# A change to a kernel

A Trainium2 kernel in Tile for eight cores. Each change is traced through the code before it is run; then its result is given, and at the end why.

## The inputs

From the reference program:

~~~python
kernel_name = 'mk_early_fusion_d1_tok_img1024_r4_d7e3c1'
~~~

The reference program's inputs, by name, type and shape, before any split over the cores:

~~~text
x: bfloat16 [32, 3, 96, 96]
txt: bfloat16 [32, 77, 256]
L0_tok_W_lin: bfloat16 [256, 768]
L0_tok_b_lin: bfloat16 [256]
L0_tok_class_token: bfloat16 [1, 1, 256]
L0_tok_position_embeddings: bfloat16 [1, 37, 256]
L0_attn_Wq: bfloat16 [256, 256]
L0_attn_Wk: bfloat16 [256, 256]
L0_attn_Wv: bfloat16 [256, 256]
L0_attn_Wo: bfloat16 [256, 256]
L0_ffn_gate_w: bfloat16 [8, 256]
L0_ffn_expert_w: bfloat16 [8, 256, 256]
~~~

## The kernel

This version passes the check below.

~~~python
import numpy as np
import ml_dtypes
import concourse.bass as bass
import concourse.tile as tile
from concourse import mybir
from concourse.libnrt import PhysicalAddress, get_dma_mask_from_physical, logical_to_physical_core_id
BF = mybir.dt.bfloat16
F32 = mybir.dt.float32
ALU = mybir.AluOpType
AF = mybir.ActivationFunctionType
AX = mybir.AxisListType
ALL = ("core_a", "core_b", "hbm")
def input_shard_spec():
    return {
        "x": (ALL, None, None, None),
        "txt": (ALL, None, None),
        "L0_ffn_expert_w": (ALL, None, None),
    }
def _consts():
    ident = np.eye(128, dtype=np.float32)
    s39 = np.zeros((128, 128), np.float32)
    stx = np.zeros((128, 2, 128), np.float32)
    for i in range(2):
        for p in range(37):
            s39[p, i * 64 + p] = 1
        s39[37, i * 64 + 1 : i * 64 + 37] = 1
        s39[38, i * 64] = 1
    for i in range(2):
        for s in range(27):
            stx[s, i, i * 64 + 37 + s] = 1
    ones2 = np.zeros((128, 2), np.float32)
    ones2[:64, 0] = 1
    ones2[64:, 1] = 1
    mf = np.zeros((128, 4), np.float32)
    for p in range(128):
        mf[p, 1 + 2 * ((p // 16) % 2)] = 1
    return np.concatenate([ident, s39, stx.reshape(128, 256), ones2, mf], 1)
def kernel(tc, ins, outs):
    nc = tc.nc
    x, txt = ins["x"], ins["txt"]
    wl, bl = ins["L0_tok_W_lin"], ins["L0_tok_b_lin"]
    cls, pos = ins["L0_tok_class_token"], ins["L0_tok_position_embeddings"]
    wq, wk, wv, wo = (ins["L0_attn_W" + n] for n in "qkvo")
    gw, ew = ins["L0_ffn_gate_w"], ins["L0_ffn_expert_w"]
    out = outs[0]
    cb_np = _consts()
    NCB = cb_np.shape[1]
    cb_d = nc.inline_tensor(cb_np.astype(ml_dtypes.bfloat16))
    PE, DV, AC, PO, SP = nc.tensor, nc.vector, nc.scalar, nc.gpsimd, nc.sync
    EPS = 1e-5
    PT_ = PhysicalAddress
    with tc.sbuf_pool(name="sb", bufs=1) as sb, \
         tc.sbuf_pool(name="sm", bufs=4) as sm, \
         tc.sbuf_pool(name="ym", bufs=6) as ymp, \
         tc.psum_pool(name="ph", bufs=1) as ph, \
         tc.psum_pool(name="pw", bufs=5) as pw:
        lab = [sb.tile([128, 8, 256], BF, name=f"lab{t}") for t in range(2)]
        lcd = sb.tile([100, 8, 2, 256], BF, name="lcd")
        eT = sb.tile([128, 8, 512], BF, name="eT")
        with tc.collective(replica_groups=[list(range(8))],
                           shared_outs=[lab[0][:], lab[1][:], lcd[:], eT[:]], sems=4) as cc:
            s_e, s_cd, s_a, s_b = cc.sems
            xt = sb.tile([128, 4, 64, 16], BF, name="xt")
            xt32 = xt[:].bitcast(F32)
            wl_s = sb.tile([128, 2, 2, 1024], BF, name="wl_s")
            wl32 = wl_s[:].bitcast(F32)
            DV.memset(wl32[:, :, :, 384:512], 0.0)
            DV.memset(xt32[:, :, 0:1, :], 0.0)
            DV.memset(xt32[:, :, 37:64, :], 0.0)
            DV.memset(xt32[32:64, :, 1:37, :], 0.0)
            cb = sb.tile([128, NCB], BF, name="cb")
            AC.dma_start(cb[:], cb_d[:, :])
            SP.dma_start(wl_s[:, :, 0, 0:768], wl.rearrange("(t p) f -> p t f", p=128))
            mh = sb.tile([128, 1], F32, name="mh")
            for c in range(3):
                eng = (SP, AC, PO)[c]
                for b in range(4):
                    eng.dma_start(
                        xt[c * 16 : c * 16 + 16, b, 1:37, :].rearrange("p (a w) x -> p a (w x)", a=6),
                        x[b, c].rearrange("(a y) w -> y a w", y=16))
            PO.memset(mh[:], -0.5)
            ew_s = sb.tile([128, 2, 256], BF, name="ew_s")
            SP.dma_start(ew_s[:], ew[0].rearrange("(t p) c -> p t c", p=128))
            tb = sb.tile([100, 2, 256], BF, name="tb")
            for i in range(2):
                SP.dma_start(tb[50 * i : 50 * i + 50], txt.rearrange("(t i) s d -> i s t d", i=2)[i, 27:77])
            gs = sb.tile([8, 256], BF, name="gs")
            PO.dma_start(gs[:], gw[:, :])
            ta = sb.tile([27, 4, 256], BF, name="ta")
            PO.dma_start(ta[:], txt[:, 0:27, :].rearrange("b s d -> s b d"))
            pb = sb.tile([39, 256], BF, name="pb")
            AC.dma_start(pb[0:37, :], pos[0])
            SP.dma_start(pb[37:38, :], bl.rearrange("(o d) -> o d", o=1))
            AC.dma_start(pb[38:39, :], cls[0])
            wsb = {}
            for n, w_ in (("k", wk), ("q", wq), ("v", wv), ("o", wo)):
                wsb[n] = sb.tile([128, 2, 256], BF, name="w" + n)
                SP.dma_start(wsb[n][:], w_.rearrange("(t p) e -> p t e", p=128))
            ident = cb[:, 0:128]
            ones2 = cb[:, 512:514]
            mf = cb[:, 514:518].bitcast(F32)
            vb = sb.tile([128, 2, 2, 8, 34], BF, name="vb")
            PO.memset(vb[:], 0.0)
            PO.tensor_copy(vb[:, :, :, :, 32:34].rearrange("p t i j o -> p (t i j) o"),
                           ones2.unsqueeze(1).to_broadcast([128, 32, 2]))
            idf = sb.tile([128, 128], F32, name="idf")
            PO.tensor_copy(idf[:], ident)
            wT = sb.tile([128, 8, 2, 128], BF, name="wT")
            for t in range(2):
                DV.tensor_copy(wl_s[:, t, 1, 0:760], wl_s[:, t, 0, 8:768])
            wl_v = wl_s[:].rearrange("p t h (f x) -> p t (h f) x", x=16)
            for g in range(4):
                tp = pw.tile([128, 2, 2, 128], BF, name="tp", tag="w")
                for j in range(2):
                    for t in range(2):
                        PE.transpose(tp[:, j, t, :], wl_v[:, t, :, 2 * g + j], ident)
                (AC.copy if g % 2 else DV.tensor_copy)(wT[:, 2 * g : 2 * g + 2], tp[:])
            for b in range(4):
                DV.tensor_copy(xt[64:128, b, 1:37, 0:8], xt[0:64, b, 1:37, 8:16])
            H = [ph.tile([128, 256], F32, name=f"H{t}") for t in range(2)]
            for t in range(2):
                for j in range(8):
                    PE.matmul(H[t][:], xt[:, 2 * t : 2 * t + 2, :, j].rearrange("p i s -> p (i s)"),
                              wT[:, j].rearrange("p t d -> p (t d)"), start=(j == 0), stop=False, skip_group_check=True)
                for i in range(2):
                    PE.matmul(H[t][:], cb[0:27, 256 + 128 * i : 384 + 128 * i], ta[:, 2 * t + i, :], start=False, stop=False, skip_group_check=True)
                PE.matmul(H[t][:], cb[0:39, 128:256], pb[:], start=False, stop=True, skip_group_check=True)
            gT = sb.tile([128, 2, 8], F32, name="gT")
            tg = pw.tile([128, 2, 8], BF, name="tg", tag="w")
            for c in range(2):
                PE.transpose(tg[:, c, :], gs[:, c * 128 : c * 128 + 128], ident[:8, :8])
            DV.tensor_copy(gT[:], tg[:])
            eo = sb.tile([128, 2, 2, 128], BF, name="eo")
            tpe = pw.tile([128, 2, 2, 128], BF, name="tpe", tag="w")
            for c in range(2):
                for t in range(2):
                    PE.transpose(tpe[:, c, t, :], ew_s[:, t, c * 128 : c * 128 + 128], ident)
            AC.mul(eo[:], tpe[:], 0.5)
            inc = cc.remote_dma_broadcast_einops(eT[:], eo[:].rearrange("p c t d -> p (c t d)"),
                                                 remote_sem=s_e, repeat="R p f -> S p R f")
            cc.wait_inc(s_e, inc, acquire=[eT[:]])
            def stats(src, T):
                st = sm.tile([128, 6], F32, name="st")
                mv = sm.tile([128, 2], F32, name="mv")
                rs = sm.tile([128, 1], F32, name="rs")
                DV.bn_stats(st[:T], src)
                DV.bn_aggr(mv[:T], st[:T])
                ve = sm.tile([128, 1], F32, name="ve")
                PO.tensor_scalar(ve[:T], mv[:T, 1:2], EPS, None, ALU.add)
                PO.tensor_tensor(rs[:T], ve[:T], mh[:T], ALU.pow)
                return mv, rs
            km = sb.tile([128, 2, 2, 2, 2, 64], BF, name="km")
            qs = sb.tile([128, 2, 2, 128], BF, name="qs")
            for t in range(2):
                mv, rs = stats(H[t][:], 128)
                xh = sm.tile([128, 256], BF, name="xh")
                DV.tensor_scalar(xh[:], H[t][:], mv[:, 0:1], rs[:], ALU.subtract, ALU.mult)
                tpx = pw.tile([128, 2, 128], BF, name="tpx", tag="w")
                for c in range(2):
                    PE.transpose(tpx[:, c, :], xh[:, c * 128 : c * 128 + 128], ident)
                xD = sb.tile([128, 2, 128], BF, name=f"xD{t}")
                AC.copy(xD[:], tpx[:])
                kp = pw.tile([128, 2, 128], F32, name="kp", tag="w")
                qp = pw.tile([128, 2, 128], F32, name="qp", tag="w")
                vp = pw.tile([128, 2, 8, 16], F32, name="vp", tag="w")
                for n, dst in (("k", kp), ("q", qp)):
                    for e in range(2):
                        for c in range(2):
                            PE.matmul(dst[:, e, :], wsb[n][:, c, e * 128 : e * 128 + 128], xD[:, c, :],
                                      start=(c == 0), stop=(c == 1), skip_group_check=True)
                kv = kp[:].rearrange("p e (i k) -> p e i k", i=2)
                DV.tensor_scalar(km[:, t, :, :, 0, :], kv, mf[:, 0:1], None, ALU.mult)
                AC.activation(km[:, t, :, :, 1, :], kv, AF.Copy, scale=mf[:, 1:2])
                AC.copy(qs[:, t], qp[:])
                for o in range(2):
                    for i in range(2):
                        for c in range(2):
                            PE.matmul(vp[64 * o : 64 * o + 64, i], xD[:, c, 64 * i : 64 * i + 64],
                                      wsb["v"][:, c, :].rearrange("p (j o d) -> p o j d", o=2, d=16)[:, o],
                                      start=(c == 0 and i == 0), stop=(c == 1 and i == 1), skip_group_check=True)
                for o in range(2):
                    (DV.tensor_copy, AC.copy)[o](
                        vb[64 * o : 64 * o + 64, t, :, :, 16 * o : 16 * o + 16].rearrange("p i j d -> p (i j) d"),
                        vp[64 * o : 64 * o + 64].rearrange("p i j d -> p (i j) d"))
            Pt = sb.tile([128, 4, 4, 128], BF, name="Pt")
            S = []
            for r in range(4):
                S.append(pw.tile([128, 2, 2, 2, 64], F32, name="S", tag="w"))
            for t in range(2):
                for e in range(2):
                    for r in range(4):
                        for i in range(2):
                            rows = slice(32 * r, 32 * r + 32)
                            PE.matmul(S[r][64 * i : 64 * i + 64, t, e],
                                      qs[rows, t, e, 64 * i : 64 * i + 64],
                                      km[rows, t, e, i].rearrange("p o k -> p (o k)"),
                                      start=(t == 0 and e == 0), stop=False, skip_group_check=True)
            for r in range(4):
                nm = sm.tile([128, 8], BF, name="nm")
                sv = S[r][:].rearrange("p t e o k -> p (t e o) k")
                with nc.allow_low_precision(reason="row max rounded to bf16"):
                    DV.tensor_reduce(nm[:], sv, axis=AX.X, op=ALU.max, negate=True)
                PE.matmul(sv, ident, nm[:].unsqueeze(2).to_broadcast([128, 8, 64]), start=False, stop=True, skip_group_check=True)
                pr = sm.tile([128, 4, 128], BF, name="pr")
                AC.activation(pr[:].rearrange("p a b -> p (a b)"), S[r][:].rearrange("p t e o k -> p (t e o k)"), AF.Exp, scale=0.25)
                tp = pw.tile([128, 4, 128], BF, name="tpp", tag="w")
                for a in range(4):
                    PE.transpose(tp[:, a, :], pr[:, a, :], ident)
                (DV.tensor_copy if r < 2 else AC.copy)(Pt[:, r], tp[:])
            for t in range(2):
                cp = pw.tile([128, 2, 4, 34], F32, name="cp", tag="w")
                for e in range(2):
                    for r in range(4):
                        for i in range(2):
                            PE.matmul(cp[64 * i : 64 * i + 64, e, r, :], Pt[:, r, 2 * t + e, 64 * i : 64 * i + 64],
                                      vb[:, t, i, 4 * e + r, :], start=(e == 0 and r == 0), stop=True, skip_group_check=True)
                rd = sm.tile([128, 8, 2], F32, name="rd")
                cv = cp[:].rearrange("p e r d -> p (e r) d")
                DV.reciprocal(rd[:], cv[:, :, 32:34])
                cn = sm.tile([128, 256], BF, name="cn")
                DV.tensor_tensor(cn[:].rearrange("p (j o d) -> p j o d", j=8, o=2),
                                 cv[:, :, 0:32].rearrange("p j (o d) -> p j o d", o=2),
                                 rd[:].unsqueeze(3).to_broadcast([128, 8, 2, 16]), ALU.mult)
                tpc = pw.tile([128, 2, 128], BF, name="tpc", tag="w")
                for c in range(2):
                    PE.transpose(tpc[:, c, :], cn[:, c * 128 : c * 128 + 128], ident)
                cT = sb.tile([128, 2, 128], BF, name=f"cT{t}")
                AC.copy(cT[:], tpc[:])
                for e in range(2):
                    PE.matmul(H[t][:], cT[:, e, :], wsb["o"][:, e, :], start=False, stop=(e == 1), skip_group_check=True)
            def moe(src, T, acc, nm, dst):
                mv, rs = stats(src, T)
                nrs = sm.tile([128, 1], F32, name="nrs")
                PO.tensor_scalar(nrs[:T], rs[:T], -0.5, None, ALU.mult)
                hc = sm.tile([128, 256], F32, name="hc")
                DV.tensor_scalar(hc[:T], src, mv[:T, 0:1], None, ALU.subtract)
                tpx = pw.tile([128, 2, 128], F32, name="tpm", tag="w")
                for c in range(2):
                    PE.transpose(tpx[:, c, :T], hc[:T, c * 128 : c * 128 + 128], idf[:T, :T])
                xT = sm.tile([128, 2, 128], BF, name="xT")
                xTf = sm.tile([128, 2, 128], F32, name="xTf")
                DV.tensor_copy(xTf[:, :, :T], tpx[:, :, :T])
                AC.copy(xT[:, :, :T], tpx[:, :, :T])
                lg = pw.tile([128, 8], F32, name="lg", tag="w")
                for c in range(2):
                    PE.matmul(lg[:T], xTf[:, c, :T], gT[:, c, :], start=(c == 0), stop=(c == 1))
                top = sm.tile([128, 8], F32, name="top")
                DV.max(top[:T], lg[:T])
                nt = sm.tile([128, 1], F32, name="nt")
                DV.tensor_scalar(nt[:T], top[:T, 0:1], top[:T, 1:2], nrs[:T], ALU.add, ALU.mult)
                th = sm.tile([128, 8], F32, name="th")
                AC.activation(th[:T], lg[:T], AF.Tanh, bias=nt[:T], scale=rs[:T])
                mk = sm.tile([128, 8], F32, name="mk")
                DV.tensor_scalar(mk[:T], lg[:T], top[:T, 1:2], rs[:T], ALU.is_ge, ALU.mult)
                we = sm.tile([128, 8], F32, name="we")
                DV.scalar_tensor_tensor(we[:T], th[:T], 1.0, mk[:T], ALU.add, ALU.mult)
                for q in range(4):
                    ep = pw.tile([128, 2, 256], F32, name="ep", tag="w")
                    for c in range(2):
                        PE.matmul(ep[:T], xT[:, c, :T], eT[:, 2 * q : 2 * q + 2, 256 * c : 256 * c + 256],
                                  start=(c == 0), stop=(c == 1))
                    ye = ymp.tile([128, 2, 256], BF, name="ye")
                    if q % 2 == 0:
                        DV.tensor_tensor(ye[:T], ep[:T], we[:T, 2 * q : 2 * q + 2].unsqueeze(2).to_broadcast([T, 2, 256]), ALU.mult)
                    else:
                        for a in range(2):
                            w1 = we[:T, 2 * q + a : 2 * q + a + 1]
                            if q == 3 and a == 0:
                                DV.tensor_scalar(ye[:T, a, :], ep[:T, a, :], w1, None, ALU.mult)
                            else:
                                AC.activation(ye[:T, a, :], ep[:T, a, :], AF.Copy, scale=w1)
                    for a in range(2):
                        PE.matmul(acc[:T], ident[:T, :T], ye[:T, a, :], start=False, stop=(q == 3 and a == 1), skip_group_check=True)
                DV.tensor_copy(dst, acc[:T])
            for t in range(2):
                acc = ph.tile([128, 256], F32, name="acc", tag="acc")
                PE.matmul(acc[:100], ident[:100, :100], tb[:, t, :], start=True, stop=False, skip_group_check=True)
                moe(tb[:, t, :], 100, acc, f"c{t}", lcd[:, 0, t, :])
            for t in range(2):
                moe(H[t][:], 128, H[t], f"b{t}", lab[t][:, 0, :])
            o5 = out.rearrange("(r t i) s d -> t i s r d", t=2, i=2)
            o4 = out.rearrange("(r i) s d -> i s r d", i=2)
            PA = {}
            def arms(engines, rank0, others):
                for arm in tc.SwitchCoreId(engines):
                    lg_ = arm.logical
                    rank = lg_ % 8
                    base = lg_ - rank
                    phys = [logical_to_physical_core_id(base % 128 + k, arm.node_id_4, trn_type="TRN2") for k in range(8)]
                    assert phys[rank] == arm.pa.phys
                    if rank == 0:
                        tot = sum(bin(get_dma_mask_from_physical(phys[k], phys[0])).count("1") for k in range(1, 8))
                        rank0(tot)
                    else:
                        tgt = PT_.from_phys(phys[0], node_id=arm.node_id_4)
                        mask = get_dma_mask_from_physical(phys[rank], phys[0])
                        others(rank, dict(pid=tgt.pnc, routing_id=tgt.rid, dma_engine_mask=mask))
            def r0_cd(tot):
                cc.wait_entry_barrier(synchronizes=[lcd[:]])
                cc.wait_inc(s_cd, tot, acquire=[lcd[:]])
                for i in range(2):
                    SP.dma_start(o4[i, 64:114], lcd[50 * i : 50 * i + 50].rearrange("p r t d -> p (r t) d"))
            def rk_cd(rank, kw):
                cc.remote_dma(lcd[:, rank].rearrange("p t d -> p (t d)"), lcd[:, 0].rearrange("p t d -> p (t d)"), remote_sem=s_cd, **kw)
            def r0_ab(tot):
                for t, s_ in ((0, s_a), (1, s_b)):
                    cc.wait_inc(s_, tot, acquire=[lab[t][:]])
                    for i in range(2):
                        SP.dma_start(o5[t, i, 0:64], lab[t][64 * i : 64 * i + 64])
            def rk_ab(rank, kw):
                for t, s_ in ((0, s_a), (1, s_b)):
                    cc.remote_dma(lab[t][:, rank], lab[t][:, 0], remote_sem=s_, **kw)
            ENG = [mybir.EngineType.Pool, mybir.EngineType.SP]
            arms(ENG, r0_cd, rk_cd)
            arms(ENG, r0_ab, rk_ab)
~~~

## The check

Each version is built for the chip and then run in the instruction-level simulator with its race detector on. The run must end, and the outputs must be finite and agree with the reference within bounds. A version can fail by a data race, a semaphore race, a deadlock, NaN or inf, wrong values, a read of memory that it has not written, or a refusal by the build. The simulator fills memory that was never written with NaN and refuses most reads of bytes that still belong to an earlier tile. Tile gives a tile its slot at its first write; tiles of one tag take their slots in the order in which the code first writes them, while other ready work may be reordered; a deadlock over slots is found when the kernel is built. The race detector takes semaphore waits and drains, with what follows from them, as order. Queue order serves between TensorE's matmuls and transposes, except in the row-tile case below; on another engine it does not order a compute instruction's write after an earlier compute instruction's read, whatever the distance. It also counts as data races, when nothing orders them, two engines on one PSUM bank and 32-partition quadrant, reads included; two matmuls from different row tiles of one tiling mode into one bank and quadrant; and two Pool instructions in which different Q7 cores both read or both write the same 16 partitions, the cores being counted from each operand's start partition. A wait on an engine's compute instruction covers its earlier compute instructions. Most reads of SBUF or PSUM bytes last written under another tensor's name are refused, padding included.

## Change 1, to the kernel above

~~~diff
--- before.py
+++ after.py
@@ -53,7 +53,7 @@
          tc.sbuf_pool(name="sm", bufs=4) as sm, \
          tc.sbuf_pool(name="ym", bufs=6) as ymp, \
          tc.psum_pool(name="ph", bufs=1) as ph, \
-         tc.psum_pool(name="pw", bufs=5) as pw:
+         tc.psum_pool(name="pw", bufs=6) as pw:
         lab = [sb.tile([128, 8, 256], BF, name=f"lab{t}") for t in range(2)]
         lcd = sb.tile([100, 8, 2, 256], BF, name="lcd")
         eT = sb.tile([128, 8, 512], BF, name="eT")
@@ -62,222 +62,356 @@
             s_e, s_cd, s_a, s_b = cc.sems
             xt = sb.tile([128, 4, 64, 16], BF, name="xt")
             xt32 = xt[:].bitcast(F32)
-            wl_s = sb.tile([128, 2, 2, 1024], BF, name="wl_s")
-            wl32 = wl_s[:].bitcast(F32)
-            DV.memset(wl32[:, :, :, 384:512], 0.0)
-            DV.memset(xt32[:, :, 0:1, :], 0.0)
-            DV.memset(xt32[:, :, 37:64, :], 0.0)
-            DV.memset(xt32[32:64, :, 1:37, :], 0.0)
+            wl_s = [sb.tile([128, 2, 64, 16], BF, name=f"wl{t}") for t in range(2)]
+            zz = sb.tile([128, 512], BF, name="zz")
+            dm = sb.tile([128, 1], F32, name="dm")
+            mh = sb.tile([128, 1], F32, name="mh")
             cb = sb.tile([128, NCB], BF, name="cb")
-            AC.dma_start(cb[:], cb_d[:, :])
-            SP.dma_start(wl_s[:, :, 0, 0:768], wl.rearrange("(t p) f -> p t f", p=128))
-            mh = sb.tile([128, 1], F32, name="mh")
-            for c in range(3):
-                eng = (SP, AC, PO)[c]
-                for b in range(4):
-                    eng.dma_start(
-                        xt[c * 16 : c * 16 + 16, b, 1:37, :].rearrange("p (a w) x -> p a (w x)", a=6),
-                        x[b, c].rearrange("(a y) w -> y a w", y=16))
-            PO.memset(mh[:], -0.5)
             ew_s = sb.tile([128, 2, 256], BF, name="ew_s")
-            SP.dma_start(ew_s[:], ew[0].rearrange("(t p) c -> p t c", p=128))
             tb = sb.tile([100, 2, 256], BF, name="tb")
-            for i in range(2):
-                SP.dma_start(tb[50 * i : 50 * i + 50], txt.rearrange("(t i) s d -> i s t d", i=2)[i, 27:77])
             gs = sb.tile([8, 256], BF, name="gs")
-            PO.dma_start(gs[:], gw[:, :])
             ta = sb.tile([27, 4, 256], BF, name="ta")
-            PO.dma_start(ta[:], txt[:, 0:27, :].rearrange("b s d -> s b d"))
             pb = sb.tile([39, 256], BF, name="pb")
-            AC.dma_start(pb[0:37, :], pos[0])
-            SP.dma_start(pb[37:38, :], bl.rearrange("(o d) -> o d", o=1))
-            AC.dma_start(pb[38:39, :], cls[0])
-            wsb = {}
-            for n, w_ in (("k", wk), ("q", wq), ("v", wv), ("o", wo)):
-                wsb[n] = sb.tile([128, 2, 256], BF, name="w" + n)
-                SP.dma_start(wsb[n][:], w_.rearrange("(t p) e -> p t e", p=128))
+            wsb = {n: sb.tile([128, 2, 256], BF, name="w" + n) for n in "kqvo"}
+            vb = sb.tile([128, 2, 2, 8, 34], BF, name="vb")
+            wT = sb.tile([128, 8, 2, 128], BF, name="wT")
+            gT = sb.tile([128, 2, 8], BF, name="gT")
+            eo = sb.tile([128, 2, 2, 128], BF, name="eo")
+            km = sb.tile([128, 2, 2, 2, 2, 64], BF, name="km")
+            qs = sb.tile([128, 2, 2, 128], BF, name="qs")
+            xD = [sb.tile([128, 2, 128], BF, name=f"xD{t}") for t in range(2)]
+            cT = [sb.tile([128, 2, 128], BF, name=f"cT{t}") for t in range(2)]
+            Pt = sb.tile([128, 4, 4, 128], BF, name="Pt")
+            H = [ph.tile([128, 256], F32, name=f"H{t}") for t in range(2)]
             ident = cb[:, 0:128]
             ones2 = cb[:, 512:514]
             mf = cb[:, 514:518].bitcast(F32)
-            vb = sb.tile([128, 2, 2, 8, 34], BF, name="vb")
-            PO.memset(vb[:], 0.0)
-            PO.tensor_copy(vb[:, :, :, :, 32:34].rearrange("p t i j o -> p (t i j) o"),
-                           ones2.unsqueeze(1).to_broadcast([128, 32, 2]))
-            idf = sb.tile([128, 128], F32, name="idf")
-            PO.tensor_copy(idf[:], ident)
-            wT = sb.tile([128, 8, 2, 128], BF, name="wT")
-            for t in range(2):
-                DV.tensor_copy(wl_s[:, t, 1, 0:760], wl_s[:, t, 0, 8:768])
-            wl_v = wl_s[:].rearrange("p t h (f x) -> p t (h f) x", x=16)
-            for g in range(4):
-                tp = pw.tile([128, 2, 2, 128], BF, name="tp", tag="w")
-                for j in range(2):
+            def wtile(shape, dt, name):
+                return pw.tile(shape, dt, name=name, tag="w")
+            def ldx(eng, c, b):
+                eng.dma_start(
+                    xt[c * 16 : c * 16 + 16, b, 1:37, :].rearrange("p (a w) x -> p a (w x)", a=6),
+                    x[b, c].rearrange("(a y) w -> y a w", y=16))
+            with tc.manual_schedule():
+                DV.memset(zz[:].bitcast(F32), 0.0)
+                DV.memset(dm[:], 0.0)
+                DV.memset(xt32[32:64, :, 1:37, 0:4], 0.0)
+                for t in range(2):
+                    for h in range(2):
+                        DV.memset(wl_s[t][:].bitcast(F32)[:, h, 48:64, 0:4], 0.0)
+                for b in range(4):
+                    DV.memset(xt32[:, b, 0:1, 0:4], 0.0)
+                    DV.memset(xt32[:, b, 37:64, 0:4], 0.0)
+                for t in range(2):
+                    SP.dma_start(wl_s[t][:, 0, 0:48, :].rearrange("p f x -> p (f x)"), wl[t * 128 : t * 128 + 128, :])
+                AC.dma_start(cb[:], cb_d[:, :])
+                AC.dma_start(ew_s[:], ew[0].rearrange("(t p) c -> p t c", p=128))
+                for b in range(4):
+                    ldx(SP, 0, b)
+                for b in range(4):
+                    ldx(PO, 1, b)
+                ldx(AC, 2, 0)
+                ldx(AC, 2, 1)
+                ldx(PO, 2, 2)
+                ldx(PO, 2, 3)
+                for i in range(2):
+                    SP.dma_start(tb[50 * i : 50 * i + 50], txt.rearrange("(t i) s d -> i s t d", i=2)[i, 27:77])
+                SP.dma_start(gs[:], gw[:, :])
+                AC.dma_start(pb[0:37, :], pos[0])
+                SP.dma_start(ta[:], txt[:, 0:27, :].rearrange("b s d -> s b d"))
+                SP.dma_start(pb[37:38, :], bl.rearrange("(o d) -> o d", o=1))
+                SP.dma_start(pb[38:39, :], cls[0])
+                for n, w_ in (("k", wk), ("q", wq), ("v", wv), ("o", wo)):
+                    SP.dma_start(wsb[n][:], w_.rearrange("(t p) e -> p t e", p=128))
+                PO.memset(mh[:], -0.5)
+                PO.memset(vb[:], 0.0)
+                PO.tensor_copy(vb[:, :, :, :, 32:34].rearrange("p t i j o -> p (t i j) o"),
+                               ones2.unsqueeze(1).to_broadcast([128, 32, 2]))
+                warm = wtile([128, 512], F32, "warm")
+                for k in range(7):
+                    PE.matmul(warm[:], zz[:, 0:128], zz[:], start=True, stop=True)
+                AC.activation(dm[:], dm[:], AF.Exp)
+                for t in range(2):
+                    DV.tensor_copy(wl_s[t][:, 1, 0:48, 0:8], wl_s[t][:, 0, 0:48, 8:16])
+                def wtr(g, ev):
+                    tp = wtile([128, 2, 2, 128], BF, "tp")
+                    for j in range(2):
+                        for t in range(2):
+                            PE.transpose(tp[:, j, t, :], wl_s[t][:].rearrange("p h f x -> p (h f) x")[:, :, 2 * g + j], ident)
+                    ev(wT[:, 2 * g : 2 * g + 2], tp[:])
+                def xcp(b):
+                    DV.tensor_copy(xt[64:112, b, 1:37, 0:8], xt[0:48, b, 1:37, 8:16])
+                wtr(0, DV.tensor_copy)
+                wtr(1, AC.copy)
+                tpe = wtile([128, 2, 2, 128], BF, "tpe")
+                for c in range(2):
                     for t in range(2):
-                        PE.transpose(tp[:, j, t, :], wl_v[:, t, :, 2 * g + j], ident)
-                (AC.copy if g % 2 else DV.tensor_copy)(wT[:, 2 * g : 2 * g + 2], tp[:])
-            for b in range(4):
-                DV.tensor_copy(xt[64:128, b, 1:37, 0:8], xt[0:64, b, 1:37, 8:16])
-            H = [ph.tile([128, 256], F32, name=f"H{t}") for t in range(2)]
-            for t in range(2):
-                for j in range(8):
-                    PE.matmul(H[t][:], xt[:, 2 * t : 2 * t + 2, :, j].rearrange("p i s -> p (i s)"),
-                              wT[:, j].rearrange("p t d -> p (t d)"), start=(j == 0), stop=False, skip_group_check=True)
-                for i in range(2):
-                    PE.matmul(H[t][:], cb[0:27, 256 + 128 * i : 384 + 128 * i], ta[:, 2 * t + i, :], start=False, stop=False, skip_group_check=True)
-                PE.matmul(H[t][:], cb[0:39, 128:256], pb[:], start=False, stop=True, skip_group_check=True)
-            gT = sb.tile([128, 2, 8], F32, name="gT")
-            tg = pw.tile([128, 2, 8], BF, name="tg", tag="w")
-            for c in range(2):
-                PE.transpose(tg[:, c, :], gs[:, c * 128 : c * 128 + 128], ident[:8, :8])
-            DV.tensor_copy(gT[:], tg[:])
-            eo = sb.tile([128, 2, 2, 128], BF, name="eo")
-            tpe = pw.tile([128, 2, 2, 128], BF, name="tpe", tag="w")
-            for c in range(2):
-                for t in range(2):
-                    PE.transpose(tpe[:, c, t, :], ew_s[:, t, c * 128 : c * 128 + 128], ident)
-            AC.mul(eo[:], tpe[:], 0.5)
-            inc = cc.remote_dma_broadcast_einops(eT[:], eo[:].rearrange("p c t d -> p (c t d)"),
-                                                 remote_sem=s_e, repeat="R p f -> S p R f")
-            cc.wait_inc(s_e, inc, acquire=[eT[:]])
-            def stats(src, T):
-                st = sm.tile([128, 6], F32, name="st")
-                mv = sm.tile([128, 2], F32, name="mv")
-                rs = sm.tile([128, 1], F32, name="rs")
-                DV.bn_stats(st[:T], src)
-                DV.bn_aggr(mv[:T], st[:T])
-                ve = sm.tile([128, 1], F32, name="ve")
-                PO.tensor_scalar(ve[:T], mv[:T, 1:2], EPS, None, ALU.add)
-                PO.tensor_tensor(rs[:T], ve[:T], mh[:T], ALU.pow)
-                return mv, rs
-            km = sb.tile([128, 2, 2, 2, 2, 64], BF, name="km")
-            qs = sb.tile([128, 2, 2, 128], BF, name="qs")
-            for t in range(2):
-                mv, rs = stats(H[t][:], 128)
-                xh = sm.tile([128, 256], BF, name="xh")
-                DV.tensor_scalar(xh[:], H[t][:], mv[:, 0:1], rs[:], ALU.subtract, ALU.mult)
-                tpx = pw.tile([128, 2, 128], BF, name="tpx", tag="w")
-                for c in range(2):
-                    PE.transpose(tpx[:, c, :], xh[:, c * 128 : c * 128 + 128], ident)
-                xD = sb.tile([128, 2, 128], BF, name=f"xD{t}")
-                AC.copy(xD[:], tpx[:])
-                kp = pw.tile([128, 2, 128], F32, name="kp", tag="w")
-                qp = pw.tile([128, 2, 128], F32, name="qp", tag="w")
-                vp = pw.tile([128, 2, 8, 16], F32, name="vp", tag="w")
-                for n, dst in (("k", kp), ("q", qp)):
-                    for e in range(2):
+                        PE.transpose(tpe[:, c, t, :], ew_s[:, t, c * 128 : c * 128 + 128], ident)
+                AC.mul(eo[:], tpe[:], 0.5)
+                wtr(2, DV.tensor_copy)
+                xcp(0)
+                xcp(1)
+                wtr(3, DV.tensor_copy)
+                xcp(2)
+                xcp(3)
+                inc = cc.remote_dma_broadcast_einops(eT[:], eo[:].rearrange("p c t d -> p (c t d)"),
+                                                     remote_sem=s_e, repeat="R p f -> S p R f")
+                cc.wait_inc(s_e, inc, acquire=[eT[:]])
+                def embed(t):
+                    for j in range(8):
+                        PE.matmul(H[t][:], xt[0:112, 2 * t : 2 * t + 2, :, j].rearrange("p i s -> p (i s)"),
+                                  wT[0:112, j].rearrange("p t d -> p (t d)"), start=(j == 0), stop=False, skip_group_check=True)
+                    for i in range(2):
+                        PE.matmul(H[t][:], cb[0:27, 256 + 128 * i : 384 + 128 * i], ta[:, 2 * t + i, :], start=False, stop=False, skip_group_check=True)
+                    PE.matmul(H[t][:], cb[0:39, 128:256], pb[:], start=False, stop=True, skip_group_check=True)
+                class Z:
+                    pass
+                def stats(z, src, T):
+                    z.src, z.T = src, T
+                    st = sm.tile([128, 6], F32, name="st")
+                    z.mv = sm.tile([128, 2], F32, name="mv")
+                    DV.bn_stats(st[:T], src)
+                    DV.bn_aggr(z.mv[:T], st[:T])
+                def rstd(z):
+                    T = z.T
+                    ve = sm.tile([128, 1], F32, name="ve")
+                    z.rs = sm.tile([128, 1], F32, name="rs")
+                    PO.tensor_scalar(ve[:T], z.mv[:T, 1:2], EPS, None, ALU.add)
+                    PO.tensor_tensor(z.rs[:T], ve[:T], mh[:T], ALU.pow)
+                def hi(z):
+                    T = z.T
+                    z.hi = sm.tile([128, 256], BF, name="hi")
+                    DV.tensor_scalar(z.hi[:T], z.src, z.mv[:T, 0:1], None, ALU.subtract)
+                def lo(z):
+                    T = z.T
+                    z.lo = sm.tile([128, 256], BF, name="lo")
+                    DV.scalar_tensor_tensor(z.lo[:T], z.src, z.mv[:T, 0:1], z.hi[:T], ALU.subtract, ALU.subtract)
+                def tr(src, T, dst, ev):
+                    tp = wtile([128, 2, 128], BF, "tpx")
+                    for c in range(2):
+                        PE.transpose(tp[:, c, :T], src[:T, c * 128 : c * 128 + 128], ident[:T, :T])
+                    ev(dst[:, :, :T], tp[:, :, :T])
+                def tr_hi(z):
+                    z.xT = sm.tile([128, 2, 128], BF, name="xT")
+                    tr(z.hi, z.T, z.xT, AC.copy)
+                def tr_lo(z):
+                    z.xL = sm.tile([128, 2, 128], BF, name="xL")
+                    tr(z.lo, z.T, z.xL, DV.tensor_copy)
+                def logits(z):
+                    z.lg = wtile([128, 8], F32, "lg")
+                    n = 0
+                    for s_ in (z.xT, z.xL):
                         for c in range(2):
-                            PE.matmul(dst[:, e, :], wsb[n][:, c, e * 128 : e * 128 + 128], xD[:, c, :],
-                                      start=(c == 0), stop=(c == 1), skip_group_check=True)
-                kv = kp[:].rearrange("p e (i k) -> p e i k", i=2)
-                DV.tensor_scalar(km[:, t, :, :, 0, :], kv, mf[:, 0:1], None, ALU.mult)
-                AC.activation(km[:, t, :, :, 1, :], kv, AF.Copy, scale=mf[:, 1:2])
-                AC.copy(qs[:, t], qp[:])
-                for o in range(2):
-                    for i in range(2):
-                        for c in range(2):
-                            PE.matmul(vp[64 * o : 64 * o + 64, i], xD[:, c, 64 * i : 64 * i + 64],
-                                      wsb["v"][:, c, :].rearrange("p (j o d) -> p o j d", o=2, d=16)[:, o],
-                                      start=(c == 0 and i == 0), stop=(c == 1 and i == 1), skip_group_check=True)
-                for o in range(2):
-                    (DV.tensor_copy, AC.copy)[o](
-                        vb[64 * o : 64 * o + 64, t, :, :, 16 * o : 16 * o + 16].rearrange("p i j d -> p (i j) d"),
-                        vp[64 * o : 64 * o + 64].rearrange("p i j d -> p (i j) d"))
-            Pt = sb.tile([128, 4, 4, 128], BF, name="Pt")
-            S = []
-            for r in range(4):
-                S.append(pw.tile([128, 2, 2, 2, 64], F32, name="S", tag="w"))
-            for t in range(2):
-                for e in range(2):
-                    for r in range(4):
-                        for i in range(2):
-                            rows = slice(32 * r, 32 * r + 32)
-                            PE.matmul(S[r][64 * i : 64 * i + 64, t, e],
-                                      qs[rows, t, e, 64 * i : 64 * i + 64],
-                                      km[rows, t, e, i].rearrange("p o k -> p (o k)"),
-                                      start=(t == 0 and e == 0), stop=False, skip_group_check=True)
-            for r in range(4):
-                nm = sm.tile([128, 8], BF, name="nm")
-                sv = S[r][:].rearrange("p t e o k -> p (t e o) k")
-                with nc.allow_low_precision(reason="row max rounded to bf16"):
-                    DV.tensor_reduce(nm[:], sv, axis=AX.X, op=ALU.max, negate=True)
-                PE.matmul(sv, ident, nm[:].unsqueeze(2).to_broadcast([128, 8, 64]), start=False, stop=True, skip_group_check=True)
-                pr = sm.tile([128, 4, 128], BF, name="pr")
-                AC.activation(pr[:].rearrange("p a b -> p (a b)"), S[r][:].rearrange("p t e o k -> p (t e o k)"), AF.Exp, scale=0.25)
-                tp = pw.tile([128, 4, 128], BF, name="tpp", tag="w")
-                for a in range(4):
-                    PE.transpose(tp[:, a, :], pr[:, a, :], ident)
-                (DV.tensor_copy if r < 2 else AC.copy)(Pt[:, r], tp[:])
-            for t in range(2):
-                cp = pw.tile([128, 2, 4, 34], F32, name="cp", tag="w")
-                for e in range(2):
-                    for r in range(4):
-                        for i in range(2):
-                            PE.matmul(cp[64 * i : 64 * i + 64, e, r, :], Pt[:, r, 2 * t + e, 64 * i : 64 * i + 64],
-                                      vb[:, t, i, 4 * e + r, :], start=(e == 0 and r == 0), stop=True, skip_group_check=True)
-                rd = sm.tile([128, 8, 2], F32, name="rd")
-                cv = cp[:].rearrange("p e r d -> p (e r) d")
-                DV.reciprocal(rd[:], cv[:, :, 32:34])
-                cn = sm.tile([128, 256], BF, name="cn")
-                DV.tensor_tensor(cn[:].rearrange("p (j o d) -> p j o d", j=8, o=2),
-                                 cv[:, :, 0:32].rearrange("p j (o d) -> p j o d", o=2),
-                                 rd[:].unsqueeze(3).to_broadcast([128, 8, 2, 16]), ALU.mult)
-                tpc = pw.tile([128, 2, 128], BF, name="tpc", tag="w")
-                for c in range(2):
-                    PE.transpose(tpc[:, c, :], cn[:, c * 128 : c * 128 + 128], ident)
-                cT = sb.tile([128, 2, 128], BF, name=f"cT{t}")
-                AC.copy(cT[:], tpc[:])
-                for e in range(2):
-                    PE.matmul(H[t][:], cT[:, e, :], wsb["o"][:, e, :], start=False, stop=(e == 1), skip_group_check=True)
-            def moe(src, T, acc, nm, dst):
-                mv, rs = stats(src, T)
-                nrs = sm.tile([128, 1], F32, name="nrs")
-                PO.tensor_scalar(nrs[:T], rs[:T], -0.5, None, ALU.mult)
-                hc = sm.tile([128, 256], F32, name="hc")
-                DV.tensor_scalar(hc[:T], src, mv[:T, 0:1], None, ALU.subtract)
-                tpx = pw.tile([128, 2, 128], F32, name="tpm", tag="w")
-                for c in range(2):
-                    PE.transpose(tpx[:, c, :T], hc[:T, c * 128 : c * 128 + 128], idf[:T, :T])
-                xT = sm.tile([128, 2, 128], BF, name="xT")
-                xTf = sm.tile([128, 2, 128], F32, name="xTf")
-                DV.tensor_copy(xTf[:, :, :T], tpx[:, :, :T])
-                AC.copy(xT[:, :, :T], tpx[:, :, :T])
-                lg = pw.tile([128, 8], F32, name="lg", tag="w")
-                for c in range(2):
-                    PE.matmul(lg[:T], xTf[:, c, :T], gT[:, c, :], start=(c == 0), stop=(c == 1))
-                top = sm.tile([128, 8], F32, name="top")
-                DV.max(top[:T], lg[:T])
-                nt = sm.tile([128, 1], F32, name="nt")
-                DV.tensor_scalar(nt[:T], top[:T, 0:1], top[:T, 1:2], nrs[:T], ALU.add, ALU.mult)
-                th = sm.tile([128, 8], F32, name="th")
-                AC.activation(th[:T], lg[:T], AF.Tanh, bias=nt[:T], scale=rs[:T])
-                mk = sm.tile([128, 8], F32, name="mk")
-                DV.tensor_scalar(mk[:T], lg[:T], top[:T, 1:2], rs[:T], ALU.is_ge, ALU.mult)
-                we = sm.tile([128, 8], F32, name="we")
-                DV.scalar_tensor_tensor(we[:T], th[:T], 1.0, mk[:T], ALU.add, ALU.mult)
-                for q in range(4):
-                    ep = pw.tile([128, 2, 256], F32, name="ep", tag="w")
+                            PE.matmul(z.lg[: z.T], s_[:, c, : z.T], gT[:, c, :], start=(n == 0), stop=(n == 3))
+                            n += 1
+                def gate(z):
+                    T = z.T
+                    top = sm.tile([128, 8], F32, name="top")
+                    DV.max(top[:T], z.lg[:T])
+                    nt = sm.tile([128, 1], F32, name="nt")
+                    DV.tensor_scalar(nt[:T], top[:T, 0:1], top[:T, 1:2], -0.5, ALU.add, ALU.mult)
+                    df = sm.tile([128, 8], F32, name="df")
+                    DV.tensor_scalar(df[:T], z.lg[:T], nt[:T], None, ALU.add)
+                    th = sm.tile([128, 8], F32, name="th")
+                    AC.activation(th[:T], df[:T], AF.Tanh, scale=z.rs[:T])
+                    mk = sm.tile([128, 8], F32, name="mk")
+                    DV.tensor_scalar(mk[:T], z.lg[:T], top[:T, 1:2], z.rs[:T], ALU.is_ge, ALU.mult)
+                    z.we = sm.tile([128, 8], F32, name="we")
+                    DV.scalar_tensor_tensor(z.we[:T], th[:T], 1.0, mk[:T], ALU.add, ALU.mult)
+                def ex_mm(z, q):
+                    ep = wtile([128, 2, 256], F32, "ep")
+                    z.ep = getattr(z, "ep", {})
+                    z.ep[q] = ep
                     for c in range(2):
-                        PE.matmul(ep[:T], xT[:, c, :T], eT[:, 2 * q : 2 * q + 2, 256 * c : 256 * c + 256],
+                        PE.matmul(ep[: z.T], z.xT[:, c, : z.T], eT[:, 2 * q : 2 * q + 2, 256 * c : 256 * c + 256],
                                   start=(c == 0), stop=(c == 1))
+                def ex_sc(z, q, eng):
+                    T, ep = z.T, z.ep[q]
                     ye = ymp.tile([128, 2, 256], BF, name="ye")
-                    if q % 2 == 0:
-                        DV.tensor_tensor(ye[:T], ep[:T], we[:T, 2 * q : 2 * q + 2].unsqueeze(2).to_broadcast([T, 2, 256]), ALU.mult)
+                    z.ye = getattr(z, "ye", {})
+                    z.ye[q] = ye
+                    if eng is DV:
+                        DV.tensor_tensor(ye[:T], ep[:T], z.we[:T, 2 * q : 2 * q + 2].unsqueeze(2).to_broadcast([T, 2, 256]), ALU.mult)
                     else:
                         for a in range(2):
-                            w1 = we[:T, 2 * q + a : 2 * q + a + 1]
-                            if q == 3 and a == 0:
-                                DV.tensor_scalar(ye[:T, a, :], ep[:T, a, :], w1, None, ALU.mult)
-                            else:
-                                AC.activation(ye[:T, a, :], ep[:T, a, :], AF.Copy, scale=w1)
+                            AC.activation(ye[:T, a, :], ep[:T, a, :], AF.Copy, scale=z.we[:T, 2 * q + a : 2 * q + a + 1])
+                def ex_ac(z, q, last=False):
+                    T = z.T
                     for a in range(2):
-                        PE.matmul(acc[:T], ident[:T, :T], ye[:T, a, :], start=False, stop=(q == 3 and a == 1), skip_group_check=True)
-                DV.tensor_copy(dst, acc[:T])
-            for t in range(2):
-                acc = ph.tile([128, 256], F32, name="acc", tag="acc")
-                PE.matmul(acc[:100], ident[:100, :100], tb[:, t, :], start=True, stop=False, skip_group_check=True)
-                moe(tb[:, t, :], 100, acc, f"c{t}", lcd[:, 0, t, :])
-            for t in range(2):
-                moe(H[t][:], 128, H[t], f"b{t}", lab[t][:, 0, :])
+                        PE.matmul(z.acc[:T], ident[:T, :T], z.ye[q][:T, a, :], start=False, stop=(last and a == 1), skip_group_check=True)
+                def acc_cd(z, t):
+                    z.acc = wtile([128, 256], F32, "acc")
+                    PE.matmul(z.acc[:100], ident[:100, :100], tb[:, t, :], start=True, stop=False, skip_group_check=True)
+                A, B, C, D = Z(), Z(), Z(), Z()
+                def proj(t):
+                    kp = wtile([128, 2, 128], F32, "kp")
+                    qp = wtile([128, 2, 128], F32, "qp")
+                    vp = wtile([128, 2, 8, 16], F32, "vp")
+                    for n, dst in (("k", kp), ("q", qp)):
+                        for e in range(2):
+                            for c in range(2):
+                                PE.matmul(dst[:, e, :], wsb[n][:, c, e * 128 : e * 128 + 128], xD[t][:, c, :],
+                                          start=(c == 0), stop=(c == 1), skip_group_check=True)
+                    for o in range(2):
+                        for i in range(2):
+                            for c in range(2):
+                                PE.matmul(vp[64 * o : 64 * o + 64, i], xD[t][:, c, 64 * i : 64 * i + 64],
+                                          wsb["v"][:, c, :].rearrange("p (j o d) -> p o j d", o=2, d=16)[:, o],
+                                          start=(c == 0 and i == 0), stop=(c == 1 and i == 1), skip_group_check=True)
+                    kv = kp[:].rearrange("p e (i k) -> p (e i) k", i=2)
+                    kd = km[:, t].rearrange("p e i o k -> p (e i) o k")
+                    for o in range(2):
+                        DV.tensor_scalar(kd[:, :, o, :], kv, mf[:, o : o + 1], None, ALU.mult)
+                    AC.copy(qs[:, t], qp[:])
+                    for o in range(2):
+                        AC.copy(vb[64 * o : 64 * o + 64, t, :, :, 16 * o : 16 * o + 16].rearrange("p i j d -> p (i j) d"),
+                                vp[64 * o : 64 * o + 64].rearrange("p i j d -> p (i j) d"))
+                def xh(z, t):
+                    z.xh = sm.tile([128, 256], BF, name="xh")
+                    DV.tensor_scalar(z.xh[:], z.src, z.mv[:, 0:1], z.rs[:], ALU.subtract, ALU.mult)
+                tg = wtile([128, 2, 8], BF, "tg")
+                for c in range(2):
+                    PE.transpose(tg[:, c, :], gs[:, c * 128 : c * 128 + 128], ident[:8, :8])
+                DV.tensor_copy(gT[:], tg[:])
+                embed(0)
+                for z, t in ((C, 0), (D, 1)):
+                    stats(z, tb[:, t, :], 100)
+                    rstd(z)
+                    hi(z)
+                    lo(z)
+                embed(1)
+                stats(A, H[0][:], 128)
+                rstd(A)
+                stats(B, H[1][:], 128)
+                rstd(B)
+                tr_hi(C)
+                tr_lo(C)
+                logits(C)
+                xh(A, 0)
+                tr(A.xh, 128, xD[0], AC.copy)
+                gate(C)
+                proj_order = None
+                xh(B, 1)
+                proj(0)
+                tr(B.xh, 128, xD[1], AC.copy)
+                acc_cd(C, 0)
+                ex_mm(C, 0)
+                ex_mm(C, 1)
+                ex_sc(C, 0, DV)
+                ex_sc(C, 1, AC)
+                proj(1)
+                ex_mm(C, 2)
+                ex_sc(C, 2, DV)
+                ex_ac(C, 0)
+                ex_ac(C, 1)
+                S = [wtile([128, 2, 2, 2, 64], F32, "S") for r in range(4)]
+                for t in range(2):
+                    for e in range(2):
+                        for r in range(4):
+                            for i in range(2):
+                                rows = slice(32 * r, 32 * r + 32)
+                                PE.matmul(S[r][64 * i : 64 * i + 64, t, e],
+                                          qs[rows, t, e, 64 * i : 64 * i + 64],
+                                          km[rows, t, e, i].rearrange("p o k -> p (o k)"),
+                                          start=(t == 0 and e == 0), stop=False, skip_group_check=True)
+                ex_ac(C, 2)
+                nm, pr = [None] * 4, [None] * 4
+                def smax(r):
+                    nm[r] = sm.tile([128, 8], BF, name="nm")
+                    with nc.allow_low_precision(reason="row max rounded to bf16"):
+                        DV.tensor_reduce(nm[r][:], S[r][:].rearrange("p t e o k -> p (t e o) k"), axis=AX.X, op=ALU.max, negate=True)
+                def ssub(r):
+                    PE.matmul(S[r][:].rearrange("p t e o k -> p (t e o) k"), ident,
+                              nm[r][:].unsqueeze(2).to_broadcast([128, 8, 64]), start=False, stop=True, skip_group_check=True)
+                def sexp(r):
+                    pr[r] = sm.tile([128, 4, 128], BF, name="pr")
+                    AC.activation(pr[r][:].rearrange("p a b -> p (a b)"), S[r][:].rearrange("p t e o k -> p (t e o k)"), AF.Exp, scale=0.25)
+                def ptr(r, ev):
+                    tp = wtile([128, 4, 128], BF, "tpp")
+                    for a in range(4):
+                        PE.transpose(tp[:, a, :], pr[r][:, a, :], ident)
+                    ev(Pt[:, r], tp[:])
+                smax(0)
+                ssub(0)
+                sexp(0)
+                smax(1)
+                ssub(1)
+                sexp(1)
+                smax(2)
+                ssub(2)
+                smax(3)
+                ptr(0, DV.tensor_copy)
+                sexp(2)
+                ssub(3)
+                ptr(1, DV.tensor_copy)
+                sexp(3)
+                ptr(2, AC.copy)
+                ptr(3, DV.tensor_copy)
+                cps, cns = [None] * 2, [None] * 2
+                def pv(t):
+                    cp = cps[t] = wtile([128, 2, 4, 34], F32, "cp")
+                    for r in range(4):
+                        for e in range(2):
+                            for i in range(2):
+                                PE.matmul(cp[64 * i : 64 * i + 64, e, r, :], Pt[:, r, 2 * t + e, 64 * i : 64 * i + 64],
+                                          vb[:, t, i, 4 * e + r, :], start=(e == 0 and r == 0), stop=True, skip_group_check=True)
+                def ctx(t):
+                    rd = sm.tile([128, 8, 2], F32, name="rd")
+                    cv = cps[t][:].rearrange("p e r d -> p (e r) d")
+                    DV.reciprocal(rd[:], cv[:, :, 32:34])
+                    cns[t] = sm.tile([128, 256], BF, name="cn")
+                    DV.tensor_tensor(cns[t][:].rearrange("p (j o d) -> p j o d", j=8, o=2),
+                                     cv[:, :, 0:32].rearrange("p j (o d) -> p j o d", o=2),
+                                     rd[:].unsqueeze(3).to_broadcast([128, 8, 2, 16]), ALU.mult)
+                def wout(t):
+                    for e in range(2):
+                        PE.matmul(H[t][:], cT[t][:, e, :], wsb["o"][:, e, :], start=False, stop=(e == 1), skip_group_check=True)
+                pv(0)
+                pv(1)
+                ctx(0)
+                tr(cns[0], 128, cT[0], AC.copy)
+                ctx(1)
+                wout(0)
+                tr(cns[1], 128, cT[1], AC.copy)
+                ex_mm(C, 3)
+                ex_sc(C, 3, AC)
+                wout(1)
+                stats(A, H[0][:], 128)
+                rstd(A)
+                hi(A)
+                lo(A)
+                tr_hi(A)
+                stats(B, H[1][:], 128)
+                rstd(B)
+                tr_lo(A)
+                logits(A)
+                ex_ac(C, 3, True)
+                hi(B)
+                gate(A)
+                AC.copy(lcd[:, 0, 0, :], C.acc[:100])
+                lo(B)
+                tr_hi(B)
+                tr_lo(B)
+                logits(B)
+                tr_hi(D)
+                tr_lo(D)
+                logits(D)
+                gate(B)
+                gate(D)
+                acc_cd(D, 1)
+                for q in range(4):
+                    ex_mm(D, q)
+                    ex_sc(D, q, (DV, AC)[q % 2])
+                    ex_ac(D, q, q == 3)
+                AC.copy(lcd[:, 0, 1, :], D.acc[:100])
+                for z, t in ((A, 0), (B, 1)):
+                    z.acc = H[t]
+                    for q in range(4):
+                        ex_mm(z, q)
+                        ex_sc(z, q, (DV, AC)[q % 2])
+                    for q in range(4):
+                        ex_ac(z, q, q == 3)
+                    AC.copy(lab[t][:, 0, :], z.acc[:])
             o5 = out.rearrange("(r t i) s d -> t i s r d", t=2, i=2)
             o4 = out.rearrange("(r i) s d -> i s r d", i=2)
             PA = {}
~~~

### Trace

1. The hunks, in order.
 - `pw` goes from 5 to 6 slots, and the `acc` tag leaves `ph`. `acc` becomes a `pw` tile of tag "w".
 - `wl_s` is split into `wl0`, `wl1` of [128,2,64,16]. The zero fills of `wl_s` and `xt` shrink to columns 0:8. `zz`, `dm` and `warm` are new.
 - DMAs move between SP, AC and PO. The body goes under `tc.manual_schedule()`.
 - The embedding contracts over partitions 0:112.
 - `gT` becomes bf16. The fp32 transposes become `hi` and `lo` bf16 parts, and logits become four matmuls.
 - The gate applies `rs` later. `km`, `vb` and `ye` change engines. `pv` reorders its loops. The four token groups A, B, C, D are interleaved.
 - The semaphores and the final transfers are unchanged.

2. PSUM banks. `ph` holds H0 and H1, two banks. `pw` holds six, each tile at most 2 KiB: `warm` is 512 fp32, `ep` 2×256 fp32, `S` 2·2·2·64 fp32. Total 8 of 8 banks, so it fits exactly.

3. Does the embedding read unwritten bytes of `xt`? It reads `xt[0:112, ..., j]` with j 0..7. Rows 0 and 37:64 are zeroed on all partitions by `xt32[:, b, 0:1, 0:4]` and `xt32[:, b, 37:64, 0:4]`; four fp32 are bf16 columns 0:8. Rows 1:37 on partitions 0..47 come from `ldx` with c = 0, 1, 2. Partitions 48..63 come from `xt32[32:64, :, 1:37, 0:4]`, written before the c=2 loads of 32..47. Partitions 64..111 come from `xcp`, which reads `xt[0:48, ..., 8:16]`, all DMA data. Columns 8:16 of partitions 48..63 are unwritten but no longer read. Closed by the 0:48 and 0:112 bounds.

4. The same for `wT`. The transpose reads `(h f)` = 128 columns at x = 2g+j in 0..7. For h=0, f 0..47 is DMA and 48..63 zero. For h=1, f 0..47 is the copy of columns 8:16 and 48..63 is zero. All written. Row h·64+f pairs with `xt` partition f (x below 8) or 64+f (x+8), as `xcp` lays it out. The old copy of flat 8:768 into 0:760 gave the same values for x below 8. Rows 112..127 of `wT` are zero and are dropped. Values agree.

5. Does `warm` cause trouble? Seven matmuls on one bank, one engine, never read; its operand `zz` is wholly zeroed through the fp32 view. `dm` is written before the in-place Exp. Neither value reaches an output.

6. Slots of tag "w" in program order. The early `tp`, `tpe`, `tg`, `tpx` are each evacuated by the next lines. `lg` of C lives to `gate(C)`, with one `tpx` beside it. `proj(0)` takes three, then `tpx`. `acc_cd(C, 0)` opens a slot kept until `AC.copy(lcd[:, 0, 0, :], C.acc[:100])`. With it: ep0, ep1, then three of `proj(1)`, totalling at most 6, with ep0 and ep1 consumers already issued before `proj(1)`. Four `S` plus `acc` are 5, and `tpp` is the sixth. `ptr(0)` follows `sexp(0)`, so S0 is releasable too. Two `cp`, one `tpx`, `ep` and `acc` are at most 5. Later `lg` B and D with `tpx`, then `acc` D and one `ep`, stay below 6.

7. Does a long-lived tile stop a later one if slots were handed out strictly in rotation? `acc` of C would meet that six allocations later. Tile's allocation is from a free pool, so another released slot serves. Every needed release depends only on earlier lines. No cycle.

8. `sm` tags at 4 slots. `rs` is written for C, D, A, B, A, B. D's lives until `gate(D)`. C's ends in `gate(C)`, A's and B's first ones at `xh`. The fifth and sixth find three free slots. `mv` ends at `lo` or `xh`. `hi`, `lo`, `xT`, `xL`, `we`, `nm`, `pr` are each made four times. `ye` has 6: C's 0..2, their adds, then C's 3; D adds after each; A's four are added before B's. Closed.

9. Numbers of the gate. `lo` is (src − mean) − hi, so hi+lo carries about 16 bits of mantissa of the centred row; `gT` bf16 holds bf16 gate weights exactly. `df` = l − (l0+l1)/2 and tanh(rs·df) equals the old form with bias `nt` = −0.5·rs·(l0+l1). `mk` still multiplies by `rs`, and `eo` keeps 0.5. Unscaled logits with positive `rs` keep their order. The result agrees.

10. Operand rules. `lo` has `src` in PSUM for A and B, and `hi` in SBUF: one PSUM tensor. For C and D both inputs are SBUF at partition 0, so one quadrant; the Trainium skill's Vector page ties the hang to inputs starting in different quadrants. `xcp` runs 48 partitions from 0 to 64 with a single input. Pointer scalars of `mk` are both fp32. `mf` starts at byte 1028, a multiple of 4. Pool reads no PSUM: `rstd` takes `mv`, `mh`, `ve`. Vector and Scalar PSUM operands are only read.

11. Accumulation flags. `pv` now loops r, e, i with `start=(e == 0 and r == 0)`. The first trip r=0, e=0 starts partitions 0..63 (i=0) and 64..127 (i=1); the last is r=3, e=1, i=1 on a disjoint column block. Later writes find clear bits and overwrite, as the PSUM page of the Trainium skill describes. `acc` starts once in its own bank. H0 and H1 start only in `embed` and later adds find set bits. `ep` and `lg` have their own banks.

12. Bank conflicts. `km` is now evacuated from `kp` by DV alone, `vp` by AC alone, and each `ep` by one engine. `S` row tiles go to four different tiles, one bank each. `ssub` writes `S[r]` with 128 rows, a different tiling mode, and waits on `smax`. Two live tiles never share a bank, so `acc` beside `ep` is safe.

13. The collective. `eo` is written by `AC.mul` before the broadcast; `wait_inc` acquires `eT` before every `ex_mm`. Every core sends before it waits, so blocking one queue there ends. `lcd[:, 0]` and `lab[t][:, 0]` are written by AC before the unchanged transfers read them. How `manual_schedule` places the wait is not printed; no dependence in the printed order points backward.

14. Names and closures: `eng is DV` compares the stored object; `Z` holds tiles per group; `proj_order` is unused. C's `we` is still live at `ex_sc(C, 3, AC)`.

15. Weighing: no fault was found. The riskiest access is `embed` over 112 partitions with the reduced zero fills, closed by `xcp` and the fills of columns 0:8. The residual risk is slot order under the manual schedule, which the free pool answers. A pass is forecast.

Verdict before the run: it passes the check (chance of passing: 82 in 100).

### Result

The version passed the check.

## Why change 1 passed

A near version read memory that it had not written, or went out of bounds:

~~~text
concourse.bass_interp.WorkerFailure: Worker process crashed during simulation: 1 (exit code 1), 2 (exit code 1), 3 (exit code 1), 4 (exit code 1), 5 (exit code 1), 6 (exit code 1), 7 (exit code 1), 8 (exit code 1)
Worker 1 raised RuntimeError: Attempt to read data for sbuf tensor xt_117 (id: 10) accessed memory that's partially uninitialized
(The other workers' errors are in this exception's `raised`, and on stderr.)
~~~

From that version to this one:

~~~diff
--- before.py
+++ after.py
@@ -141,5 +141,5 @@
                     ev(wT[:, 2 * g : 2 * g + 2], tp[:])
                 def xcp(b):
-                    DV.tensor_copy(xt[64:128, b, 1:37, 0:8], xt[0:64, b, 1:37, 8:16])
+                    DV.tensor_copy(xt[64:112, b, 1:37, 0:8], xt[0:48, b, 1:37, 8:16])
                 wtr(0, DV.tensor_copy)
                 wtr(1, AC.copy)
~~~

The change narrows the zero fills of `xt` to `0:4` of the fp32 view, which is bf16 columns 0:8. The old fill `DV.memset(xt32[32:64, :, 1:37, :], 0.0)` covered all 16 columns. The loads write rows 1:37, all columns, on partitions 0 to 47 only. So columns 8:16 of partitions 48 to 63, rows 1:37, now hold bytes nobody writes.

The easiest place to break is therefore the shift copy, which reads exactly columns 8:16. The line that keeps it right is `DV.tensor_copy(xt[64:112, b, 1:37, 0:8], xt[0:48, b, 1:37, 8:16])`: it stops at partition 47. Its output ends at partition 111, and the embedding matmuls follow with `xt[0:112, ...]` and `wT[0:112, j]`, so partitions 112 to 127 are not read there either.

The near version differs in that one line: it read `xt[0:64, ..., 8:16]`. Its message names `xt_117` as "partially uninitialized", which fits partitions 0 to 47 loaded and 48 to 63 not. The message does not name the instruction, but the copy is the only differing line. In the kernel before the change, the full-width fill made the 64-partition copy legal. The deciding rule, that a copy's read of never-written bytes fails, comes from the check and the message.

On a chip. No chip run of this version is shown, and a pass in the simulator leaves that open.

The trace in hindsight. The forecast was right. Step 3 decided it: it names the unwritten columns 8:16 of partitions 48 to 63 and closes on the 0:48 and 0:112 bounds.

Step 4 is right in "Rows 112..127 of `wT` are zero and are dropped". The transpose output row is h·64+f, and with h=1 the rows 64 to 111 carry data and 112 to 127 the zeros of f 48 to 63; that part stands. Its words "All written" also stand.

Step 13 is false in "Every core sends before it waits, so blocking one queue there ends": by default `cc.wait_inc` holds no queue, and later accesses of `eT` wait for the count.

Steps 7 and 13 leaned on unseen slot and scheduling behaviour; the pass settles both for the simulator.

To carry over. When a change narrows the zero fill of a partly loaded buffer, recheck every later read of it, shift copies included, against the partitions and columns that are still written.
